# A change to a kernel

A Trainium2 kernel in raw Bass. Each change is traced through the code before it is run; then its result is given, and at the end why.

## The inputs

From the reference program:

~~~python
kernel_name = 'mk_xattn_ffn_d4_seqx_r4_7d67ff'
~~~

The reference program's inputs, by name, type and shape:

~~~text
x: float32 [8, 256, 256]
ctx_1024: float32 [8, 256, 256]
mask_BxS2_bk0: bool [8, 256]
L0_xattn_rms_scale: float32 [256]
L0_xattn_q_w: float32 [4, 256, 64]
L0_xattn_kv_w: float32 [2, 1, 256, 64]
L0_xattn_out_w: float32 [4, 64, 256]
L0_ffn_Wg: float32 [256, 8]
L0_ffn_W1: float32 [8, 256, 512]
L0_ffn_b1: float32 [8, 512]
L0_ffn_W2: float32 [8, 512, 256]
L0_ffn_b2: float32 [8, 256]
L1_xattn_Wq: float32 [256, 256]
L1_xattn_bq: float32 [256]
L1_xattn_Wk: float32 [256, 256]
L1_xattn_bk: float32 [256]
L1_xattn_Wv: float32 [256, 256]
L1_xattn_bv: float32 [256]
L1_xattn_Wo: float32 [256, 256]
L1_xattn_bo: float32 [256]
L1_ffn_gate_W: float32 [256, 8]
L1_ffn_gate_b: float32 [8]
L1_ffn_W1: float32 [8, 256, 512]
L1_ffn_b1: float32 [8, 512]
L1_ffn_W2: float32 [8, 512, 256]
L1_ffn_b2: float32 [8, 256]
L1_ffn_ln_gamma: float32 [256]
L1_ffn_ln_beta: float32 [256]
L2_xattn_ig_kernel: float32 [768, 4]
L2_xattn_ig_bias: float32 [4]
L2_xattn_fg_kernel: float32 [768, 4]
L2_xattn_fg_bias: float32 [4]
L2_xattn_outnorm_weight: float32 [4, 64]
L2_ffn_W_r: float32 [256, 256]
L2_ffn_W_k: float32 [256, 256]
L2_ffn_W_v: float32 [256, 256]
L2_ffn_mu_r: float32 [256]
L2_ffn_mu_k: float32 [256]
L3_xattn_Wq: float32 [256, 256]
L3_xattn_bq: float32 [256]
L3_xattn_Wk: float32 [256, 256]
L3_xattn_bk: float32 [256]
L3_xattn_Wv: float32 [256, 256]
L3_xattn_bv: float32 [256]
L3_xattn_Wo: float32 [256, 256]
L3_xattn_bo: float32 [256]
L3_ffn_router_w: float32 [8, 256]
L3_ffn_router_b: float32 [8]
L3_ffn_W: float32 [8, 256, 512]
L3_ffn_V: float32 [8, 256, 512]
L3_ffn_W_out: float32 [8, 512, 256]
~~~

## The kernel

This version passes the check below. Parts that the changes do not touch are left out, as marked.

~~~python
from contextlib import ExitStack
import numpy as np
import concourse.bass as bass
from concourse import mybir
F32 = mybir.dt.float32
BF16 = mybir.dt.bfloat16
I32 = mybir.dt.int32
U32 = mybir.dt.uint32
U8 = mybir.dt.uint8
ALU = mybir.AluOpType
ACT = mybir.ActivationFunctionType
AX = mybir.AxisListType
P = 128
B, S, D = 8, 256, 256
TPB = S // P
NT = B * TPB
DC = D // P
# ... lines 18 to 20 left out
R = 128
# ... lines 22 to 37 left out
    for sem in sems:
# ... lines 39 to 45 left out
    def sem(n):
        made.append(nc.alloc_semaphore(name + n))
        return made[-1]
# ... lines 49 to 85 left out
    def __init__(self, eng, sem, base=0):
        self.eng, self.sem, self.base, self.n = eng, sem, base, 0
# ... lines 88 to 96 left out
def after(eng, sem, count):
    if count > 0:
        eng.wait_ge(sem, count)
def mha_block(nc, G, ctx, sems, took, layer, ctx_t, rt, incoming=None):
    HEADS, DH = 16, D // 16
# ... lines 102 to 104 left out
    LAST = PAIRS * B
    X, PS, name = G.X, G.PS, layer + "_"
    w, vec, w_landed = G.weights["w_" + layer], G.weights["v_" + layer], G.landed[layer]
    sb = lambda n, shape, dt=F32: ctx.enter_context(nc.sbuf_tensor(name + n, shape, dt))
    sem = lambda n: sems(name + n)
    nbq = sb("nbq", [P, 2 * DC])
    q_scale = sb("q_scale", [P, 2])
    ctxT = sb("ctxT", [P, 2, DC, S])
    stats, moments = sb("stats", [P, NT, 6]), sb("moments", [P, NT, 2])
    var_eps, rstd = sb("var_eps", [P, NT]), sb("rstd", [P, NT])
    xn, xnT = sb("xn", [P, TPB, D]), sb("xnT", [P, DC, S])
# ... lines 116 to 127 left out
    xn_ready, xT_done, xnT_ready = sem("xn_ready"), sem("xT_done"), sem("xnT_ready")
    k_done, k_ready, q_done, q_ready = sem("k_done"), sem("k_ready"), sem("q_done"), sem("q_ready")
    v_done, v_ready = sem("v_done"), sem("v_ready")
# ... lines 131 to 139 left out
    ps_x, ps_q, ps_o, ps_m = PS[0], PS[1], PS[6], PS[7]
    ps_s, ps_t = [PS[2], PS[3]], [PS[4], PS[5]]
# ... lines 142 to 172 left out
    def scalar_program(act):
# ... lines 174 to 204 left out
        def outputs(g):
            act.wait_ge(pv_done, g + 1)
            after(act, oT_done, 2 * (g // 4))
            act.copy(oT[:, g % 4, :], ps_o[:, 0:S]).then_inc(oT_ready, 1)
# ... lines 209 to 234 left out
    def vector_program(vector):
# ... lines 236 to 272 left out
        def values(b):
            vector.wait_ge(v_done, b + 1)
            after(vector, pv_done, 4 * (b - 1))
            for i in range(TPB):
                ins = vector.tensor_tensor(vaug[:, b % 2, i, :, 0:DH],
                                           (ps_q if b else ps_o)[:, i * D:(i + 1) * D].rearrange("p (h v) -> p h v", v=DH),
                                           bv.rearrange("p (h v) -> p h v", v=DH), ALU.add)
            ins.then_inc(v_ready, 1)
# ... lines 281 to 336 left out
    def tensor_program(pe):
        ident = G.const("ident")
# ... lines 339 to 345 left out
        def project(i, source):
            for m in range(DC):
                for c in range(DC):
                    ins = pe.matmul(ps_q[:, m * S:(m + 1) * S], w[:, i, c, m * P:(m + 1) * P], source[:, c, :],
                                    start=c == 0, stop=c == DC - 1)
            return ins
        def project_k(b):
            pe.wait_ge(ctx_landed[b % 2], 16 * (b // 2 + 1))
            after(pe, q_ready, b + 1 if b else 0)
            project(1, ctxT[:, b % 2, :, :]).then_inc(k_done, 1)
# ... lines 356 to 367 left out
        def project_v(b):
            to = ps_q if b else ps_o
            if b:
                pe.wait_ge(k_ready, b + 1)
            after(pe, rt.counts_read, b - 3)
            for i in range(TPB):
                for c in range(DC):
                    ins = pe.matmul(to[:, i * D:(i + 1) * D], ctxT[:, b % 2, c, i * P:(i + 1) * P], w[:, 2, c, :],
                                    start=c == 0, stop=c == DC - 1)
            ins.then_inc(v_done, 1)
        def scores(u):
            t = u - BEHIND
            now, then = u < LAST, 0 <= t < LAST
# ... lines 381 to 415 left out
        def values(g):
            b, i = divmod(g, 4)
            pe.wait_ge(prob_ready, 4 * g + 4)
            if i == 0:
                pe.wait_ge(v_ready, b + 1)
            after(pe, oT_ready, g)
            for c in range(TPB):
                for j in range(4):
                    ins = pe.matmul(ps_o[32 * j:32 * j + VW, 0:S], vaug[:, b % 2, c, 4 * i + j, :],
                                    probT[:, (4 * g + j) % SLOTS, c, :], start=c == 0, stop=c == TPB - 1)
            ins.then_inc(pv_done, 1)
# ... lines 427 to 499 left out
SPARE = E * REGION
TOKENS = B * S
ROW = D + 8
TOK, TO, SHARE = D, D + 1, D + 2
LATER = 2 * ROW
class Dispatch:
    def __init__(self, nc, G, ctx, sems, name, layer, joint, capacity=None):
        sb = lambda n, shape, dt=F32: ctx.enter_context(nc.sbuf_tensor(name + n, shape, dt))
        sem = lambda n: sems(name + n)
# ... lines 509 to 519 left out
        self.before, self.ones = sb("before", [P, P], BF16), sb("ones", [P, P], BF16)
# ... lines 521 to 547 left out
        vector.tensor_copy(self.before[:, :], self.G.const("before"))
# ... lines 549 to 632 left out
        before, ones = self.before[:, :], self.ones[:, :]
# ... lines 634 to 666 left out
    def scatter(self, pool, b):
        pool.wait_ge(self.placed, b + 1)
        for t in (TPB * b, TPB * b + 1):
            for k in range(2):
                rows = self.G.rows[0 if self.joint or k == 0 else 1]
# ... lines 672 to 676 left out
    def rows(self, n):
        rows = self.G.rows[n]
        return rows.rearrange("(n k) d -> n (k d)", k=2) if n else rows
# ... lines 680 to 712 left out
def moe_block(nc, G, ctx, sems, took, name, rt, weights, biases, capacity=None, over_all=True, affine=None, out_rows=None, leaving=None):
# ... lines 714 to 717 left out
    X, PS = G.X, G.PS
    sb = lambda m, shape, dt=F32: ctx.enter_context(nc.sbuf_tensor(name + m, shape, dt))
    sem = lambda n: sems(name + n)
# ... lines 721 to 756 left out
    def combine(vector):
        for step in range(NT + 1):
            for behind, k in ((0, 0), (1, 1)):
# ... lines 760 to 766 left out
                vector.scalar_tensor_tensor(out=X[:, t, :], in0=took[:, t, k, :], scalar=share[:, k, t:t + 1],
                                            in1=X[:, t, :], op0=ALU.mult, op1=ALU.add).then_inc(added[k], 1)
    def sync_program(sync):
# ... lines 770 to 779 left out
        for p, at in enumerate(passes):
# ... lines 781 to 787 left out
            def tiles(e, lo, hi):
                sync.wait_ge(rt.padded[p][e], 16)
                rows = rows_of(sync, p, e) if e else first
                with sync.Fori(lo, hi) as j:
                    sync.wait_ge(at.xT_ready, PRIMED + j)
                    sync.dma_start(xt[:, 0:width[p]], rows(j)).then_inc(at.x_landed, 16)
            count = each_expert(ends, tiles)
            sync.wait_ge(at.xT_ready, PRIMED + count)
            sync.dma_start(xt[:, 0:width[p]], rt.rows(p)[0:R, :]).then_inc(at.x_landed, 16)
# ... lines 797 to 803 left out
        if out_rows is not None:
            for b in range(B):
                pair = slice(TPB * b, TPB * (b + 1))
                sync.wait_ge(added[1], TPB * (b + 1))
                sync.dma_start(out_rows[:, pair, :], X[:, pair, :]).then_inc(out_stored, 16)
# ... lines 809 to 811 left out
    def gpsimd_program(pool):
        for p, at in enumerate(passes):
            for i, k in enumerate((0, 1, 1)):
                at_row = 2 * TOKENS + (3 + 3 * p + i) * R
                pool.dma_start(G.yout[at_row:at_row + R, :], X[:, 0, :]).then_inc(at.stored[k], 16)
# ... lines 817 to 846 left out
    def scalar_program(act):
# ... lines 848 to 858 left out
        for p, at in enumerate(passes):
# ... lines 860 to 863 left out
            def expert(e, lo, hi):
# ... lines 865 to 871 left out
                with act.Fori(lo, hi) as j:
                    act.wait_ge(at.h_done, PRIMED + 2 * j + 1)
                    if GLU:
                        act.wait_ge(at.gated, PRIMED + j)
                        act.activation(gate[:, :, :].rearrange("p c r -> p (c r)"), ps_h[1][:, :],
                                       ACT.Sigmoid).then_inc(at.gate_ready, 1)
# ... lines 878 to 883 left out
    def vector_program(vector):
# ... lines 885 to 909 left out
            shares(vector.tensor_scalar(half[:, :], G.const("ident"), 0.5, None, ALU.mult))
        if not BOOST:
            vector.tensor_tensor(weight[:, :, :], rt.best[:, :, :], rt.best[:, :, 0:1].to_broadcast([P, NT, 8]),
                                 ALU.subtract).then_inc(shifted, 1)
# ... lines 914 to 1054 left out
def shared(nc, ctx, name):
    sems = semaphores(nc, ctx, name)
    return sems, ctx.enter_context(nc.sbuf_tensor(name + "took", [P, NT, 2, D], F32))
class Handed:
# ... lines 1059 to 1063 left out
    def load(self, eng, b):
        rows = self.yout[2 * S * b:2 * S * (b + 1), :].rearrange("(i p k) d -> p i (k d)", i=TPB, k=2)
        eng.dma_start(self.ring[:, b % 2, :, :, :].rearrange("p i k d -> p i (k d)"), rows).then_inc(self.landed[b % 2], 16)
# ... lines 1067 to 1078 left out
def l1(nc, G, a, handed):
    with ExitStack() as ctx:
        sems, took = shared(nc, ctx, "l1_")
        rt = Dispatch(nc, G, ctx, sems, "r1_", "route1", False)
        attend = mha_block(nc, G, ctx, sems, took, "mha1", a["ctxT"], rt, handed)
        experts = moe_block(nc, G, ctx, sems, took, "f1_", rt, (a["W1_1"], a["W2_1"]), (a["b1_1"], a["b2_1"]), affine=a["affine1"])
        in_one_block(nc, G.PS, rt, attend, experts)
def l3(nc, G, a):
    with ExitStack() as ctx:
        sems, took = shared(nc, ctx, "l3_")
        rt = Dispatch(nc, G, ctx, sems, "r3_", "route3", True, CAPACITY)
        attend = mha_block(nc, G, ctx, sems, took, "mha3", a["ctxT"], rt)
# ... lines 1091 to 1094 left out
def l0_attention(nc, G, ctx, sems, took, a, rt):
    HEADS, DH, HALF = 4, 64, 32
    RMS_EPS = 1e-6
    X, PS, name = G.X, G.PS, "a0_"
    sb = lambda n, shape, dt=F32: ctx.enter_context(nc.sbuf_tensor(name + n, shape, dt))
    sem = lambda n: sems(name + n)
# ... lines 1101 to 1109 left out
    xn, cn, xnT, cnT = (took[:, at, :, :] for at in range(12, 16))
# ... lines 1111 to 1120 left out
    xn_ready, cn_ready, xT_done, xnT_ready = sem("xn_ready"), sem("cn_ready"), sem("xT_done"), sem("xnT_ready")
    q_done, q_turned, q_ready = sem("q_done"), sem("q_turned"), sem("q_ready")
    k_done, k_turned, k_spread, k_ready = sem("k_done"), sem("k_turned"), sem("k_spread"), sem("k_ready")
    v_done, v_ready = sem("v_done"), sem("v_ready")
# ... lines 1125 to 1127 left out
    ps_x, ps_k, ps_o, ps_p, ps_s = PS[0], PS[1], PS[2], PS[3], PS[4:8]
    def sync_program(sync):
        def load(b, c):
            pair = slice(TPB * b, TPB * (b + 1))
            sync.dma_start(X[:, pair, :], G.x_rows[:, pair, :]).then_inc(x_in[b], 16)
# ... lines 1133 to 1152 left out
        for w_ in range(B + 1):
# ... lines 1154 to 1160 left out
    def scalar_program(act):
# ... lines 1162 to 1164 left out
        act.dma_start(mask[:, :, :].rearrange("p b s -> p (b s)"), a["kept"].to_broadcast([P, B * S])).then_inc(mask_in, 16)
# ... lines 1166 to 1173 left out
        def turned(b):
# ... lines 1175 to 1177 left out
            act.copy(cnT[:, :, :].rearrange("p c s -> p (c s)"), ps_k[:, :]).then_inc(xnT_ready, 1)
            act.copy(xnT[:, :, :].rearrange("p c s -> p (c s)"), ps_x[:, :]).then_inc(xnT_ready, 1)
# ... lines 1180 to 1183 left out
        def values(b):
            act.wait_ge(v_done, b + 1)
            after(act, pv_done, 2 * (b - 1))
            act.copy(v[:, b % 2, :, :].rearrange("p c v -> p (c v)"), ps_k[:, 0:TPB * DH]).then_inc(v_ready, 1)
# ... lines 1188 to 1211 left out
        for w_ in range(B + 1):
            now, more = w_ < B, w_ + 1 < B
# ... lines 1214 to 1238 left out
    def vector_program(vector):
        step = Chain(vector, chain_s)
# ... lines 1241 to 1282 left out
        def maximum(b, h):
            vector.wait_ge(s_done, HEADS * b + h + 1)
            vector.tensor_reduce(nmax[:, b % 2, h, :], ps_s[h][:, :].rearrange("p (i s) -> p i s", s=S),
                                 AX.X, ALU.min).then_inc(max_ready, 1)
# ... lines 1287 to 1311 left out
        for w_ in range(B + 1):
            now, more = w_ < B, w_ + 1 < B
# ... lines 1314 to 1342 left out
    def tensor_program(pe):
        ident = G.const("ident")
# ... lines 1345 to 1356 left out
        def project_k(b):
            pe.wait_ge(xnT_ready, 2 * b + 1)
            for c in range(DC):
                ins = pe.matmul(ps_k[:, 0:S], wk[:, c, :], cnT[:, c, :], start=c == 0, stop=c == DC - 1)
            ins.then_inc(k_done, 1)
        def project_q(b):
            pe.wait_ge(xnT_ready, 2 * b + 2)
# ... lines 1364 to 1374 left out
        def project_v(b):
            pe.wait_ge(k_ready, b + 1)
            for i in range(TPB):
                for c in range(DC):
                    ins = pe.matmul(ps_k[:, i * DH:(i + 1) * DH], cnT[:, c, i * P:(i + 1) * P], wv[:, c, :],
                                    start=c == 0, stop=c == DC - 1)
            ins.then_inc(v_done, 1)
        def scores(b):
# ... lines 1383 to 1385 left out
            for i in range(TPB):
                for part in (None, 0, 1):
                    for h in range(HEADS):
                        rows, to = slice(HALF * h, HALF * (h + 1)), ps_s[h][:, i * S:(i + 1) * S]
# ... lines 1390 to 1403 left out
        def values(b, j):
            pe.wait_ge(copied, HEADS * b + 2 * (j + 1))
            pe.wait_ge(v_ready, b + 1)
            after(pe, added, b)
            for c in range(TPB):
                for i in range(2):
                    ins = pe.matmul(ps_o[DH * i:DH * (i + 1), j * S:(j + 1) * S], v[:, b % 2, c, :], probT[:, 2 * j + i, c, :],
                                    start=c == 0, stop=c == TPB - 1)
            ins.then_inc(pv_done, 1)
# ... lines 1413 to 1439 left out
        for w_ in range(B + 1):
            now, more = w_ < B, w_ + 1 < B
# ... lines 1442 to 1469 left out
                route(w_ - 2, w_)
    return Programs(sync_program, gpsimd_program, scalar_program, vector_program, tensor_program)
def l2(nc, G, a):
# ... lines 1473 to 1478 stand in the diff
        sb = lambda n, shape, dt=F32: ctx.enter_context(nc.sbuf_tensor(name + n, shape, dt))
        sem = semaphores(nc, ctx, name)
        gates_w, gate_bias, out_gain = (G.weights[n] for n in ("gates_2", "gate_bias_2", "out_gain_2"))
        ctxT = sb("ctxT", [P, B, DC, S])
# ... lines 1483 to 1491 left out
        stats, moments = sb("stats", [P, 2, TPB, 6]), sb("moments", [P, B, TPB, 2])
        var_eps, rstd = sb("var_eps", [P, B, TPB]), sb("rstd", [P, B, TPB])
        f_stats, f_moments = sb("f_stats", [P, 2, TPB, 6]), sb("f_moments", [P, B, TPB, 2])
# ... lines 1495 to 1501 stand in the diff
        norm, small = sb("norm", [P, TPB, HEADS]), sb("small", [P, TPB, HEADS])
        total, root = sb("total", [P, TPB, HEADS]), sb("root", [P, TPB, HEADS])
        square, h = sb("square", [P, TPB, D]), sb("h", [P, TPB, D])
        fxn, fT, step_x = sb("fxn", [P, TPB, D]), sb("fT", [P, DC, S + 1]), sb("step_x", [P, DC, S])
        mixed, act_k = sb("mixed", [P, 2, DC, S]), sb("act_k", [P, DC, S])
        recep, out = sb("recep", [P, TPB, D]), sb("out", [P, TPB, D])
        ctx_in, w_in = [sem(f"ctx{b}_in") for b in range(B)], sem("w_in")
        laid, gates_summed = sem("laid"), sem("gates_summed")
        chain_s, act_s = sem("chain"), sem("act_steps")
# ... lines 1511 to 1517 stand in the diff
        decay_ready, cT_ready, pv_done = sem("decay_ready"), sem("cT_ready"), sem("pv_done")
        num_kept, sums_done, sums_kept, out_turned = sem("num_kept"), sem("sums_done"), sem("sums_kept"), sem("out_turned")
        sums_read, norm_ready, square_ready, total_ready, root_ready = sem("sums_read"), sem("norm_ready"), sem("square_ready"), sem("total_ready"), sem("root_ready")
        h_ready, gained, added = sem("h_ready"), sem("gained"), sem("added")
        f_var_ready, f_rstd_ready, fxn_ready = sem("f_var_ready"), sem("f_rstd_ready"), sem("fxn_ready")
        fT_done, fT_ready, k_mixed, r_mixed = sem("fT_done"), sem("fT_ready"), sem("k_mixed"), sem("r_mixed")
        k_done, relu_s, act_ready = sem("k_done"), sem("relu"), sem("act_ready")
        r_done, recep_ready = sem("r_done"), sem("recep_ready")
        v_done, out_ready, f_added = sem("v_done"), sem("out_ready"), sem("f_added")
        ps_x, ps_g, ps_s, ps_q, ps_o = PS[0], PS[1], PS[2:4], PS[4:6], PS[6:8]
        z_at, f_at, m_at, gT_at = (slice(0, 16), slice(16, 24), slice(24, 32), slice(128, 128 + S))
        by_tile = lambda ap: ap.rearrange("p (k n) -> p k n", k=TPB)
# ... lines 1530 to 1534 left out
        def _(sync):
# ... lines 1536 to 1540 left out
            for b in range(B):
                sync.dma_start(ctxT[:, b, :, :], a["ctxT"][b].rearrange("(c p) s -> p c s", p=P)).then_inc(ctx_in[b], 16)
# ... lines 1543 to 1547 left out
        def _(pool):
# ... lines 1549 to 1551 left out
            def z_add(b):
                pool.wait_ge(z_scaled, b + 1)
                z_ = fused[:, b % RING, :, :]
                pool.tensor_tensor(z_, z_, gamma[:, :].unsqueeze(1).to_broadcast([P, TPB, D]), ALU.mult).then_inc(z_gained, 1)
# ... lines 1556 to 1561 left out
            def normalize(b):
                root_of(b)
                pool.wait_ge(rstd_ready, b + 1)
                after(pool, xT_done, b - 1)
                for i in range(TPB):
# ... lines 1567 to 1581 stand in the diff
                                   G.mhalf(TPB * HEADS), ALU.pow).then_inc(root_ready, 1)
                pool.wait_ge(h_ready, b + 1)
                pool.tensor_tensor(h[:, :, :], h[:, :, :], out_gain[:, :].unsqueeze(1).to_broadcast([P, TPB, D]),
# ... lines 1585 to 1588 left out
            def f_add(b):
                pool.wait_ge(out_ready, b + 1)
                x = X[:, pair(b), :]
                pool.tensor_tensor(x, x, out[:, :, :], ALU.add).then_inc(f_added, 1)
# ... lines 1593 to 1596 left out
            z_root_of(1)
            z_add(1)
# ... lines 1599 to 1607 stand in the diff
                    normalize(w_ + 2)
                if w_ + 3 < B:
# ... lines 1610 to 1617 stand in the diff
            for i in (1, 0, 2):
                act.dma_start(w[:, i, :, :], a["w_mix"][i].rearrange("(c p) n -> p c n", p=P)).then_inc(w_in, 16)
            act.dma_start(mu[:, :, :].rearrange("p i c -> p (i c)"), a["mu_mix"]).then_inc(w_in, 16)
            def values_in(b):
                act.wait_ge(centred, b + 1)
                act.copy(v[:, pair(b), :].rearrange("p k d -> p (k d)"), ps_o[b % 2][:, :]).then_inc(v_ready, 1)
            def x_turned(b):
                act.wait_ge(xT_done, b + 1)
                after(act, qk_done, 2 * (b - 1))
                act.copy(xnT[:, b % 2, :, :].rearrange("p c s -> p (c s)"), ps_x[:, :]).then_inc(xnT_ready, 1)
            def softened(b):
                act.wait_ge(abs_ready, b + 1)
                act.activation(soft[:, :, :], soft[:, :, :], ACT.Exp, scale=-1.0).then_inc(act_s, 1)
                act.wait_ge(act_s, b + 1)
                act.activation(soft[:, :, :], soft[:, :, :], ACT.Ln, bias=1.0).then_inc(soft_ready, 1)
# ... lines 1633 to 1636 left out
            def decays(b, n):
                act.wait_ge(spread_done, 2 * b + n // 2 + 1)
                act.wait_ge(g_ready, b + 1)
                after(act, cT_ready, HEADS * (b - 1) + n + 1 if b else 0)
                for k, to, lo in BLOCKS:
                    ins = act.activation(decay[:, n, to:to + S - lo], ps_s[n % 2][:, to:to + S - lo], ACT.Exp,
                                         bias=g[:, b % 2, k, LINE * n:LINE * n + 1], scale=-1.0)
                ins.then_inc(decay_ready, 1)
# ... lines 1645 to 1652 left out
            def f_turned(b):
                act.wait_ge(fT_done, b + 1)
                after(act, r_mixed, b)
                act.copy(fT[:, :, 1:S + 1], ps_x[:, :].rearrange("p (c s) -> p c s", s=S)).then_inc(fT_ready, 1)
            def squared_relu(b):
# ... lines 1658 to 1670 stand in the diff
            values_in(1)
            values_in(2)
            softened(0)
# ... lines 1674 to 1702 stand in the diff
        def _(vector):
            step = Chain(vector, chain_s)
            def moments_of(of, stats_of, eps_of, ready, b, x=None):
                for i in range(TPB):
                    ins = vector.bn_stats(stats_of[:, b % 2, i, :], X[:, TPB * b + i, :] if x is None else x[:, i, :])
# ... lines 1708 to 1712 left out
            def z_mean_and_var(b):
                vector.wait_ge(fused_in[b % RING], 16 * (b // RING + 1))
                moments_of(z_moments, z_stats, z_var, z_ready, b, fused[:, b % RING, :, :])
# ... lines 1716 to 1724 left out
            def normalize(b):
                vector.wait_ge(rstd_ready, b + 1)
                for i in range(TPB):
                    ins = vector.tensor_scalar(xn[:, b % 2, i, :], X[:, TPB * b + i, :], moments[:, b, i, 0:1],
                                               rstd[:, b, i:i + 1], ALU.subtract, ALU.mult)
                ins.then_inc(first_ready, 1)
# ... lines 1731 to 1742 stand in the diff
                vector.wait_ge(soft_ready, b + 1)
                after(vector, summed, b)
                vector.scalar_tensor_tensor(out=lf[:, :, :], in0=z[:, :, HEADS:], scalar=0.0, in1=soft[:, :, :],
                                            op0=ALU.min, op1=ALU.subtract).then_inc(lf_ready, 1)
            def gains(b):
# ... lines 1748 to 1751 left out
                vector.tensor_copy(top[:, :, :], by_tile(ps_g[:, f_at])).then_inc(kept_f, 1)
                vector.wait_ge(kept_f, b + 1)
                vector.tensor_tensor(g[:, b % 2, :, lines], z[:, :, 0:HEADS], top[:, :, :], ALU.subtract).then_inc(g_ready, 1)
            def maxima(b):
# ... lines 1756 to 1758 left out
                vector.tensor_tensor_scan(m_rows[:, b % 2, :], zeros[:, :], ps_g[:, gT_at], -BEYOND, ALU.add, ALU.max).then_inc(m_ready, 1)
            def tops(b):
                vector.wait_ge(m_turned, b + 1)
                vector.wait_ge(g_ready, b + 1)
                vector.tensor_tensor(top[:, :, :], top[:, :, :], by_tile(ps_g[:, m_at]), ALU.add).then_inc(top_ready, 1)
            def weigh(b, n):
                vector.wait_ge(qk_done, 2 * b + n // 2 + 1)
                vector.wait_ge(decay_ready, HEADS * b + n + 1)
                after(vector, sums_done, b)
                vector.scalar_tensor_tensor(out=cT[:, n, :], in0=ps_q[n % 2][:, 0:S + P], scalar=DH ** -0.5, in1=decay[:, n, :],
                                            op0=ALU.mult, op1=ALU.mult).then_inc(cT_ready, 1)
            def keep_sums(b):
# ... lines 1771 to 1774 left out
                ins.then_inc(sums_kept, 1)
            def norms(b):
                vector.wait_ge(out_turned, b + 1)
                after(vector, total_ready, b)
                vector.tensor_copy(norm[:, :, :], by_tile(ps_o[0][:, 0:TPB * HEADS])).then_inc(sums_read, 1)
                vector.wait_ge(sums_read, b + 1)
                step(vector.scalar_tensor_tensor(out=norm[:, :, :], in0=norm[:, :, :], scalar=-1.0, in1=norm[:, :, :],
                                                 op0=ALU.mult, op1=ALU.max))
                vector.wait_ge(floor_ready, b + 1)
                vector.tensor_tensor(norm[:, :, :], norm[:, :, :], floor[:, b % 2, :, :], ALU.max).then_inc(norm_ready, 1)
                vector.wait_ge(norm_ready, b + 1)
                step(vector.tensor_scalar(norm[:, :, :], norm[:, :, :], 1e-6, None, ALU.add))
                step(vector.scalar_tensor_tensor(out=small[:, :, :], in0=norm[:, :, :], scalar=1e-6, in1=norm[:, :, :],
                                                 op0=ALU.mult, op1=ALU.mult))
                vector.wait_ge(square_ready, b + 1)
                after(vector, root_ready, b)
                step(vector.tensor_reduce(total[:, :, :].rearrange("p k n -> p (k n)"),
                                          square[:, :, :].rearrange("p k (h v) -> p (k h) v", v=DH), AX.X, ALU.add))
                vector.scalar_tensor_tensor(out=total[:, :, :], in0=total[:, :, :], scalar=1.0 / DH, in1=small[:, :, :],
                                            op0=ALU.mult, op1=ALU.add).then_inc(total_ready, 1)
# ... lines 1795 to 1800 left out
            def mix(b, i, done):
                if i:
                    vector.wait_ge(fT_ready, b + 1)
                    after(vector, r_mixed, b)
                    step(vector.tensor_tensor(step_x[:, :, :], fT[:, :, 1:S + 1], fT[:, :, 0:S], ALU.subtract))
                after(vector, k_done if i else r_done, b)
                for c in range(DC):
                    ins = vector.scalar_tensor_tensor(out=mixed[:, i, c, :], in0=step_x[:, c, :], scalar=mu[:, i, c:c + 1],
                                                      in1=fT[:, c, 0:S], op0=ALU.mult, op1=ALU.add)
                ins.then_inc(done, 1)
            def outputs(b):
# ... lines 1812 to 1818 stand in the diff
            vector.tensor_tensor(gates_w[:, 1, :, :], gates_w[:, 1, :, :], gates_w[:, 2, :, :], ALU.add).then_inc(gates_summed, 1)
            z_normalize(0)
            vector.memset(fT[:, :, 0:1], 0.0)
            vector.memset(zeros[:, :], 0.0)
            vector.memset(g[:, :, :, :], 0.0).then_inc(laid, 1)
            z_mean_and_var(1)
            mean_and_var(0)
            vector.tensor_copy(ident_b[:, :], G.const("ident"))
            vector.tensor_scalar(beyond[:, :], G.const("upto"), -BEYOND, BEYOND, ALU.mult, ALU.add).then_inc(laid, 1)
            normalize(0)
# ... lines 1829 to 1834 stand in the diff
            log_forget(0)
            normalize(1)
            gains(0)
# ... lines 1838 to 1879 stand in the diff
            def centre(b):
                pe.wait_ge(ctx_in[b], 16)
# ... lines 1882 to 1888 left out
            def turn(source):
                for c in range(DC):
                    for k in range(TPB):
                        ins = pe.transpose(ps_x[:, c * S + k * P:c * S + (k + 1) * P], source[:, k, c * P:(c + 1) * P], ident)
                return ins
            def turn_x(b):
# ... lines 1895 to 1913 stand in the diff
                pe.matmul(ps_g[:, at(0)], G.const("upto"), lf[:, 0, :], start=True, stop=True)
                pe.matmul(ps_g[:, at(1)], G.const("ones"), lf[:, 0, :], start=True, stop=False)
                pe.matmul(ps_g[:, at(1)], G.const("upto"), lf[:, 1, :], start=False, stop=True).then_inc(summed, 1)
            def turn_g(b):
                pe.wait_ge(g_ready, b + 1)
                for k in range(TPB):
                    ins = pe.transpose(ps_g[:, gT_at.start + k * P:gT_at.start + (k + 1) * P], g[:, b % 2, k, :], ident)
                ins.then_inc(gT_done, 1)
            def turn_m(b):
                pe.wait_ge(m_ready, b + 1)
                for k in range(TPB):
                    ins = pe.matmul(ps_g[:, m_at.start + HEADS * k:m_at.start + HEADS * (k + 1)],
                                    m_rows[:, b % 2, k * P:(k + 1) * P], ident[:, lines], start=True, stop=True)
                ins.then_inc(m_turned, 1)
            def spread(b, c):
# ... lines 1929 to 1936 stand in the diff
                            pe.matmul(ps_s[j][:, to:to + P], ident_b[:, :], beyond[:, :], start=True, stop=False)
                    for j in range(2):
                        line = slice(LINE * (2 * c + j), LINE * (2 * c + j + 1))
                        ins = pe.matmul(ps_s[j][:, to:to + P], G.const("first")[line, :], m_rows[line, b % 2, lo:lo + P],
                                        start=not masked, stop=True)
                ins.then_inc(spread_done, 1)
            def qk(b, c):
                after(pe, cT_ready, HEADS * b + 2 * c)
# ... lines 1945 to 1950 stand in the diff
                        ins = pe.matmul(ps_q[j][:, to:to + S - lo], ctxT[half, b, c, k * P:(k + 1) * P],
                                        xnT[half, b % 2, c, lo:S], start=True, stop=True)
                ins.then_inc(qk_done, 1)
            def values(b, c):
                pe.wait_ge(cT_ready, HEADS * b + 2 * (c + 1))
                after(pe, sums_read, b)
                for t, to, lo in ((0, 0, 0), (0, P, P), (1, P, S)):
                    for j in range(2):
                        n = 2 * c + j
                        ins = pe.matmul(ps_o[0][DH * j:DH * (j + 1), c * S + to:c * S + to + P], v[:, TPB * b + t, DH * n:DH * (n + 1)],
                                        cT[:, n, lo:lo + P], start=t == 0, stop=t == (to > 0))
                ins.then_inc(pv_done, 1)
            def sums(b):
                for k, t, lo in ((0, 0, 0), (1, 0, P), (1, 1, S)):
                    for n in range(HEADS):
                        ins = pe.matmul(ps_q[k][LINE * n:LINE * (n + 1), S + P:2 * S], G.const("ones")[:, 0:LINE],
                                        cT[:, n, lo:lo + P], start=t == 0, stop=t == k)
                ins.then_inc(sums_done, 1)
            def turn_out(b):
                pe.wait_ge(num_kept, b + 1)
                pe.wait_ge(sums_kept, b + 1)
                after(pe, h_ready, b)
                for k in range(TPB):
                    for c in range(DC):
                        pe.transpose(ps_o[1][:, k * D + c * P:k * D + (c + 1) * P], numT[:, c, k * P:(k + 1) * P], ident)
                for k in range(TPB):
                    ins = pe.matmul(ps_o[0][:, HEADS * k:HEADS * (k + 1)], sumT[:, k * P:(k + 1) * P], ident[:, lines],
                                    start=True, stop=True)
# ... lines 1979 to 1995 stand in the diff
                for k in range(TPB):
                    for c in range(DC):
                        ins = pe.matmul(to[:, k * D:(k + 1) * D], source[:, c, k * P:(k + 1) * P], w[:, i, c, :],
                                        start=c == 0, stop=c == DC - 1)
# ... lines 2000 to 2019 stand in the diff
            turn_g(0)
            centre(4)
            turn_m(0)
# ... lines 2023 to 2029 stand in the diff
                    qk(w_, 0)
                if w_ == 0:
# ... lines 2032 to 2062 stand in the diff
    def __init__(self, X, consts, PS):
        self.X, self.consts, self.PS = X, consts, PS
    def const(self, name):
        lo, hi = CONST[name]
        return self.consts[:, lo:hi]
    def mhalf(self, n):
        return self.const("half")[:, 0:n]
KEPT = {"att0": (("gain_att0", [DC]), ("wk_att0", [DC, P]), ("wv_att0", [DC, 64]), ("w_att0", [2, DC, D])),
# ... lines 2071 to 2077 stand in the diff
    x_rows = a["x"].rearrange("b (k p) d -> p (b k) d", p=P)
    out_rows = out.rearrange("b (k p) d -> p (b k) d", p=P)
    with ExitStack() as ctx:
        X = ctx.enter_context(nc.sbuf_tensor("X", [P, NT, D], F32))
        consts = ctx.enter_context(nc.sbuf_tensor("consts", [P, CONSTS], F32))
        PS = [ctx.enter_context(nc.psum_tensor(f"bank{i}", [P, 512], F32)) for i in range(8)]
# ... lines 2084 to 2086 left out
        for layer, parts in KEPT.items():
            G.landed[layer] = ctx.enter_context(nc.semaphore(f"weights_{layer}_landed"))
            for n, shape in parts:
                G.weights[n] = ctx.enter_context(nc.sbuf_tensor("kept_" + n, [P] + shape, F32))
        G.out_rows, G.out_written = out_rows, False
        G.rows = [nc.dram_tensor(f"rows{i}", ((i + 1) * (SPARE + 2 * R), ROW), F32, kind="Internal").ap() for i in range(2)]
        G.yout = nc.dram_tensor("yout", (2 * TOKENS + 9 * R, D), F32, kind="Internal").ap()
        G.x_rows, G.ctx_rows = x_rows, a["ctx"].rearrange("b (k p) d -> p (b k) d", p=P)
        def keep(eng, layer):
            for n, shape in KEPT[layer]:
                to, source = G.weights[n], a[n]
                if len(shape) == 3:
                    to, source = to[:, :, :, :].rearrange("p i c n -> p (i c) n"), source.rearrange("i (c p) n -> p (i c) n", p=P)
                elif len(shape) == 2:
                    to, source = to[:, :, :], source.rearrange("(c p) n -> p c n", p=P)
                else:
                    to = to[:, :]
                eng.dma_start(to, source).then_inc(G.landed[layer], 16)
# ... lines 2105 to 2107 left out
        with nc.Block() as block:
            @block.sync
            def _(sync):
                if not G.out_written:
                    sync.dma_start(out_rows, X[:, :, :]).then_inc(stored, 16)
# ... lines 2113 to 2154 left out
def kernel(**inputs):
# ... lines 2156 to 2159 left out
    rows = lambda a: np.broadcast_to(a.reshape(1, -1), (P, a.size))
    chunks = lambda a: T(a.reshape(-1, P))
    cat = lambda *a: np.ascontiguousarray(np.concatenate(a, axis=1))
    laid = {"x": i["x"], "consts": constants(), "ctx": i["ctx_1024"],
# ... lines 2164 to 2185 left out
    laid["w_att0"] = np.stack([wq.reshape(D, 4, 2, 32).transpose(0, 2, 1, 3).reshape(D, D), i["L0_xattn_out_w"].reshape(D, D)])
    laid["wk_att0"] = cat(wk, wk[:, 32:], wk[:, :32])
    laid["wv_att0"] = wv
# ... lines 2189 to 2195 stand in the diff
    nc = bacc.Bacc("TRN2", target_bir_lowering=False, num_devices=1)
    aps = {}
    for name, value in laid.items():
        laid[name] = np.ascontiguousarray(value)
# ... lines 2200 to 2204 left out
~~~

## The check

Each version is built for the chip and then run in the instruction-level simulator with its race detector on. The run must end, and the outputs must be finite and agree with the reference within bounds. A version can fail by a data race, a semaphore race, a deadlock, NaN or inf, wrong values, a read of memory that it has not written, or a refusal by the build. The simulator fills memory that was never written with NaN and refuses most reads of bytes that still belong to an earlier tile. The race detector takes semaphore waits and drains, with what follows from them, as order. Queue order serves between TensorE's matmuls and transposes, except in the row-tile case below; on another engine it does not order a compute instruction's write after an earlier compute instruction's read, whatever the distance. It also counts as data races, when nothing orders them, two engines on one PSUM bank and 32-partition quadrant, reads included; two matmuls from different row tiles of one tiling mode into one bank and quadrant; and two Pool instructions in which different Q7 cores both read or both write the same 16 partitions, the cores being counted from each operand's start partition. A wait on an engine's compute instruction covers its earlier compute instructions. Most reads of SBUF or PSUM bytes last written under another tensor's name are refused, padding included.

## Change 1, to the kernel above

~~~diff
--- before.py
+++ after.py
@@ -1473,6 +1473,7 @@
     HEADS, DH = 4, 64
     LINE = 32
     BEYOND = 2.0e38
+    LAG = 1
     RING = 3
     X, PS, name = G.X, G.PS, "l2_"
     with ExitStack() as ctx:
@@ -1495,7 +1496,7 @@
         f_var_eps, f_rstd = sb("f_var_eps", [P, B, TPB]), sb("f_rstd", [P, B, TPB])
         xn, xnT = sb("xn", [P, 2, TPB, D]), sb("xnT", [P, 2, DC, S])
         z, soft, lf = sb("z", [P, TPB, 2 * HEADS]), sb("soft", [P, TPB, HEADS]), sb("lf", [P, TPB, HEADS])
-        zeros = sb("zeros", [P, S])
+        zeros, z_rows = sb("zeros", [P, S]), sb("z_rows", [2 * HEADS, S])
         g, m_rows = sb("g", [P, 2, TPB, P]), sb("m_rows", [P, 2, S])
         top, floor = sb("top", [P, TPB, HEADS]), sb("floor", [P, 2, TPB, HEADS])
         decay, cT = sb("decay", [P, HEADS, S + P]), sb("cT", [P, HEADS, S + P])
@@ -1511,7 +1512,7 @@
         centred, v_ready = sem("centred"), sem("v_ready")
         var_ready, rstd_ready, xn_ready = sem("var_ready"), sem("rstd_ready"), sem("xn_ready")
         first_ready, xT_done, xnT_ready = sem("first_ready"), sem("xT_done"), sem("xnT_ready")
-        gates_done, abs_ready, soft_ready, lf_ready = sem("gates_done"), sem("abs_ready"), sem("soft_ready"), sem("lf_ready")
+        gates_done, rows_ready, z_turned, abs_ready, soft_ready, lf_ready = sem("gates_done"), sem("rows_ready"), sem("z_turned"), sem("abs_ready"), sem("soft_ready"), sem("lf_ready")
         summed, g_ready, gT_done, m_ready = sem("summed"), sem("g_ready"), sem("gT_done"), sem("m_ready")
         m_turned, kept_f, top_ready, floor_ready = sem("m_turned"), sem("kept_f"), sem("top_ready"), sem("floor_ready")
         spread_done, qk_done = sem("spread_done"), sem("qk_done")
@@ -1567,15 +1568,9 @@
                     ins = pool.tensor_scalar(xn[:, b % 2, i, :], X[:, TPB * b + i, :], moments[:, b, i, 0:1],
                                              rstd[:, b, i:i + 1], ALU.subtract, ALU.mult)
                 ins.then_inc(xn_ready, 1)
-            def f_normalize(b):
+            def f_root(b):
                 pool.wait_ge(f_var_ready, b + 1)
                 pool.tensor_tensor(f_rstd[:, b, :], f_var_eps[:, b, :], G.mhalf(TPB), ALU.pow).then_inc(f_rstd_ready, 1)
-                pool.wait_ge(f_rstd_ready, b + 1)
-                after(pool, fT_done, b)
-                for i in range(TPB):
-                    ins = pool.tensor_scalar(fxn[:, i, :], X[:, TPB * b + i, :], f_moments[:, b, i, 0:1],
-                                             f_rstd[:, b, i:i + 1], ALU.subtract, ALU.mult)
-                ins.then_inc(fxn_ready, 1)
             def finish(b):
                 pool.wait_ge(total_ready, b + 1)
                 pool.tensor_tensor(root[:, :, :].rearrange("p k n -> p (k n)"), total[:, :, :].rearrange("p k n -> p (k n)"),
@@ -1599,9 +1594,9 @@
             z_root_of(2)
             root_of(1)
             z_add(2)
-            for w_ in range(B + 2):
-                if 0 < w_ <= B:
-                    f_normalize(w_ - 1)
+            for w_ in range(B + LAG):
+                if w_ >= LAG:
+                    f_root(w_ - LAG)
                 if w_ + 3 < B:
                     z_root_of(w_ + 3)
                 if w_ + 2 < B:
@@ -1610,8 +1605,8 @@
                     z_add(w_ + 3)
                 if w_ < B:
                     finish(w_)
-                if w_ >= 2:
-                    f_add(w_ - 2)
+                if w_ >= LAG:
+                    f_add(w_ - LAG)
             pool.wait_ge(f_added, B)
         @block.scalar
         def _(act):
@@ -1658,13 +1653,13 @@
                 act.wait_ge(k_done, b + 1)
                 after(act, v_done, b)
                 k = act_k[:, :, :].rearrange("p c s -> p (c s)")
-                act.activation(k, ps_x[:, :], ACT.Relu).then_inc(relu_s, 1)
+                act.activation(k, ps_s[0][:, :], ACT.Relu).then_inc(relu_s, 1)
                 act.wait_ge(relu_s, b + 1)
                 act.activation(k, k, ACT.Square).then_inc(act_ready, 1)
             def receptance(b):
                 act.wait_ge(r_done, b + 1)
                 after(act, out_ready, b)
-                act.activation(recep[:, :, :].rearrange("p k d -> p (k d)"), ps_s[0][:, :], ACT.Sigmoid).then_inc(recep_ready, 1)
+                act.activation(recep[:, :, :].rearrange("p k d -> p (k d)"), ps_s[1][:, :], ACT.Sigmoid).then_inc(recep_ready, 1)
             act.wait_ge(laid, 1)
             values_in(0)
             x_turned(0)
@@ -1674,29 +1669,24 @@
             values_in(3)
             values_in(4)
             x_turned(1)
-            for w_ in range(B + 2):
+            for w_ in range(B + LAG):
                 now, more = w_ < B, w_ + 1 < B
                 if now:
-                    decays(w_, 0)
-                    decays(w_, 1)
-                if w_ == 0:
-                    for b in range(5, B):
-                        values_in(b)
-                if w_ >= 2:
-                    squared_relu(w_ - 2)
-                if now:
-                    decays(w_, 2)
-                    decays(w_, 3)
+                    for n in range(HEADS):
+                        decays(w_, n)
                     least(w_)
+                if w_ >= LAG:
+                    f_turned(w_ - LAG)
                 if more:
                     softened(w_ + 1)
-                if w_ >= 2:
-                    receptance(w_ - 2)
                 if now:
                     sums_out(w_)
+                if w_ >= LAG:
+                    squared_relu(w_ - LAG)
+                if now:
                     squares(w_)
-                if 0 < w_ <= B:
-                    f_turned(w_ - 1)
+                if w_ >= LAG:
+                    receptance(w_ - LAG)
                 if w_ + 2 < B:
                     x_turned(w_ + 2)
         @block.vector
@@ -1731,12 +1721,22 @@
             def f_mean_and_var(b):
                 vector.wait_ge(added, b + 1)
                 moments_of(f_moments, f_stats, f_var_eps, f_var_ready, b)
+            def f_normalize(b):
+                vector.wait_ge(f_rstd_ready, b + 1)
+                after(vector, fT_done, b)
+                for i in range(TPB):
+                    ins = vector.tensor_scalar(fxn[:, i, :], X[:, TPB * b + i, :], f_moments[:, b, i, 0:1],
+                                             f_rstd[:, b, i:i + 1], ALU.subtract, ALU.mult)
+                ins.then_inc(fxn_ready, 1)
+            def gate_rows(b):
+                vector.wait_ge(gates_done, b + 1)
+                after(vector, z_turned, b)
+                vector.tensor_scalar(z_rows[:, :], ps_g[0:2 * HEADS, gT_at], gate_bias[0:2 * HEADS, 0:1], None, ALU.add).then_inc(rows_ready, 1)
             def gates_in(b):
-                vector.wait_ge(gates_done, b + 1)
+                vector.wait_ge(z_turned, b + 1)
                 after(vector, g_ready, b)
                 after(vector, lf_ready, b)
-                step(vector.tensor_tensor(z[:, :, :], by_tile(ps_g[:, z_at]),
-                                          gate_bias[:, :].unsqueeze(1).to_broadcast([P, TPB, 2 * HEADS]), ALU.add))
+                step(vector.tensor_copy(z[:, :, :], by_tile(ps_g[:, z_at])))
                 vector.scalar_tensor_tensor(out=soft[:, :, :], in0=z[:, :, HEADS:], scalar=-1.0, in1=z[:, :, HEADS:],
                                             op0=ALU.mult, op1=ALU.max).then_inc(abs_ready, 1)
             def log_forget(b):
@@ -1812,7 +1812,7 @@
                 vector.wait_ge(v_done, b + 1)
                 vector.wait_ge(recep_ready, b + 1)
                 after(vector, f_added, b)
-                vector.tensor_tensor(out[:, :, :].rearrange("p k d -> p (k d)"), ps_s[1][:, :],
+                vector.tensor_tensor(out[:, :, :].rearrange("p k d -> p (k d)"), ps_q[0][:, :],
                                      recep[:, :, :].rearrange("p k d -> p (k d)"), ALU.mult).then_inc(out_ready, 1)
             z_mean_and_var(0)
             vector.wait_ge(G.landed["mlstm"], 16 * 3)
@@ -1829,6 +1829,7 @@
             z_normalize(1)
             z_mean_and_var(2)
             vector.wait_ge(laid, 2)
+            gate_rows(0)
             gates_in(0)
             z_normalize(2)
             mean_and_var(1)
@@ -1838,42 +1839,46 @@
             maxima(0)
             tops(0)
             vector.wait_ge(w_in, 16 * 4)
-            for w_ in range(B + 2):
+            for w_ in range(B + LAG):
                 now, more = w_ < B, w_ + 1 < B
+                if w_ >= LAG:
+                    f_mean_and_var(w_ - LAG)
                 if now:
                     weigh(w_, 0)
                     weigh(w_, 1)
-                if 0 < w_ <= B:
-                    f_mean_and_var(w_ - 1)
-                if w_ + 3 < B:
-                    z_mean_and_var(w_ + 3)
+                if w_ >= LAG:
+                    f_normalize(w_ - LAG)
                 if more:
+                    gate_rows(w_ + 1)
                     gates_in(w_ + 1)
                 if w_ + 2 < B:
                     mean_and_var(w_ + 2)
+                if w_ + 3 < B:
+                    z_mean_and_var(w_ + 3)
                 if now:
                     weigh(w_, 2)
                     weigh(w_, 3)
+                if w_ >= LAG:
+                    mix(w_ - LAG, 1, k_mixed)
+                if more:
+                    log_forget(w_ + 1)
+                if w_ >= LAG:
+                    mix(w_ - LAG, 0, r_mixed)
                 if w_ + 3 < B:
                     z_normalize(w_ + 3)
                 if more:
-                    log_forget(w_ + 1)
                     gains(w_ + 1)
                 if now:
                     keep_sums(w_)
+                    norms(w_)
                 if more:
                     maxima(w_ + 1)
-                if now:
-                    norms(w_)
-                if w_ >= 2:
-                    outputs(w_ - 2)
                 if now:
                     scale(w_)
                 if more:
                     tops(w_ + 1)
-                if 0 < w_ <= B:
-                    mix(w_ - 1, 1, k_mixed)
-                    mix(w_ - 1, 0, r_mixed)
+                if w_ >= LAG:
+                    outputs(w_ - LAG)
         @block.tensor
         def _(pe):
             ident = G.const("ident")
@@ -1895,19 +1900,23 @@
                 pe.wait_ge(first_ready, min(b + 1, 2))
                 after(pe, xn_ready, b - 1)
                 after(pe, xnT_ready, b)
-                after(pe, fT_ready, b - 2)
-                after(pe, relu_s, b - 3)
+                after(pe, fT_ready, b - 1 - LAG)
                 turn(xn[:, b % 2, :, :]).then_inc(xT_done, 1)
             def gates(b):
                 pe.wait_ge(xnT_ready, b + 1)
                 pe.wait_ge(ctx_in[b], 16)
                 after(pe, top_ready, b)
+                for i, source in ((1, ctxT[:, b, :, :]), (0, xnT[:, b % 2, :, :])):
+                    for c in range(DC):
+                        ins = pe.matmul(ps_g[0:2 * HEADS, gT_at], gates_w[:, i, c, :], source[:, c, :],
+                                        start=i == 1 and c == 0, stop=i == 0 and c == DC - 1)
+                ins.then_inc(gates_done, 1)
+            def turn_z(b):
+                pe.wait_ge(rows_ready, b + 1)
                 for k in range(TPB):
-                    for i, source in ((1, ctxT[:, b, :, :]), (0, xnT[:, b % 2, :, :])):
-                        for c in range(DC):
-                            ins = pe.matmul(ps_g[:, 2 * HEADS * k:2 * HEADS * (k + 1)], source[:, c, k * P:(k + 1) * P],
-                                            gates_w[:, i, c, :], start=i == 1 and c == 0, stop=i == 0 and c == DC - 1)
-                ins.then_inc(gates_done, 1)
+                    ins = pe.transpose(ps_g[:, 2 * HEADS * k:2 * HEADS * (k + 1)], z_rows[:, k * P:(k + 1) * P],
+                                       ident[0:2 * HEADS, 0:2 * HEADS])
+                ins.then_inc(z_turned, 1)
             def sum_up(b):
                 pe.wait_ge(lf_ready, b + 1)
                 at = lambda k: slice(f_at.start + HEADS * k, f_at.start + HEADS * (k + 1))
@@ -1929,8 +1938,8 @@
                 pe.wait_ge(m_ready, b + 1)
                 after(pe, decay_ready, HEADS * b + 2 * c)
                 if c == 0:
-                    after(pe, recep_ready, b - 2)
-                    after(pe, out_ready, b - 2)
+                    after(pe, relu_s, b - LAG)
+                    after(pe, recep_ready, b - LAG)
                 for to, lo, masked in ((0, 0, True), (P, P, False), (S, P, True)):
                     if masked:
                         for j in range(2):
@@ -1945,6 +1954,7 @@
                 if c == 0:
                     pe.wait_ge(xnT_ready, b + 1)
                     after(pe, sums_kept, b)
+                    after(pe, out_ready, b - LAG)
                 for k, to, lo in BLOCKS:
                     for j in range(2):
                         half = slice(DH * j, DH * (j + 1))
@@ -1979,17 +1989,16 @@
                 ins.then_inc(out_turned, 1)
             def turn_f(b):
                 pe.wait_ge(fxn_ready, b + 1)
-                pe.wait_ge(xnT_ready, min(b + 3, B))
+                pe.wait_ge(xnT_ready, min(b + 2 + LAG, B))
                 after(pe, fT_ready, b)
-                after(pe, relu_s, b)
                 turn(fxn).then_inc(fT_done, 1)
             def project_k(b):
                 pe.wait_ge(k_mixed, b + 1)
-                pe.wait_ge(xnT_ready, min(b + 4, B))
-                pe.wait_ge(fT_ready, b + 1)
+                pe.wait_ge(decay_ready, HEADS * min(b + 1 + LAG, B))
+                after(pe, relu_s, b)
                 for m in range(DC):
                     for c in range(DC):
-                        ins = pe.matmul(ps_x[:, m * S:(m + 1) * S], w[:, 1, c, m * P:(m + 1) * P], mixed[:, 1, c, :],
+                        ins = pe.matmul(ps_s[0][:, m * S:(m + 1) * S], w[:, 1, c, m * P:(m + 1) * P], mixed[:, 1, c, :],
                                         start=c == 0, stop=c == DC - 1)
                 ins.then_inc(k_done, 1)
             def project(to, source, i):
@@ -2000,20 +2009,21 @@
                 return ins
             def project_r(b):
                 pe.wait_ge(r_mixed, b + 1)
-                pe.wait_ge(decay_ready, HEADS * min(b + 3, B))
                 after(pe, recep_ready, b)
-                project(ps_s[0], mixed[:, 0, :, :], 0).then_inc(r_done, 1)
+                project(ps_s[1], mixed[:, 0, :, :], 0).then_inc(r_done, 1)
             def project_v(b):
                 pe.wait_ge(act_ready, b + 1)
-                pe.wait_ge(decay_ready, HEADS * min(b + 3, B))
+                pe.wait_ge(cT_ready, HEADS * min(b + 1 + LAG, B))
                 after(pe, out_ready, b)
-                project(ps_s[1], act_k, 2).then_inc(v_done, 1)
+                pe.wait_ge(sums_kept, min(b + 1 + LAG, B))
+                project(ps_q[0], act_k, 2).then_inc(v_done, 1)
             centre(0)
             turn_x(0)
             pe.wait_ge(gates_summed, 1)
             pe.wait_ge(laid, 1)
             gates(0)
             centre(1)
+            turn_z(0)
             centre(2)
             sum_up(0)
             centre(3)
@@ -2023,7 +2033,7 @@
             turn_x(1)
             pe.wait_ge(w_in, 16 * 4)
             pe.wait_ge(laid, 2)
-            for w_ in range(B + 2):
+            for w_ in range(B + LAG):
                 now, more = w_ < B, w_ + 1 < B
                 if now:
                     spread(w_, 0)
@@ -2032,31 +2042,34 @@
                     for b in range(5, B):
                         centre(b)
                     pe.wait_ge(v_ready, B)
-                if w_ >= 2:
-                    project_k(w_ - 2)
                 if more:
                     gates(w_ + 1)
                 if now:
                     spread(w_, 1)
+                if more:
+                    turn_z(w_ + 1)
+                if now:
                     qk(w_, 1)
                     values(w_, 0)
-                if w_ >= 2:
-                    project_r(w_ - 2)
-                if more:
-                    sum_up(w_ + 1)
+                if w_ >= LAG:
+                    turn_f(w_ - LAG)
                 if now:
                     values(w_, 1)
                     sums(w_)
-                if more:
-                    turn_g(w_ + 1)
-                if w_ >= 2:
-                    project_v(w_ - 2)
+                if w_ >= LAG:
+                    project_k(w_ - LAG)
                 if now:
                     turn_out(w_)
                 if more:
+                    sum_up(w_ + 1)
+                if w_ >= LAG:
+                    project_r(w_ - LAG)
+                if more:
+                    turn_g(w_ + 1)
+                if w_ >= LAG:
+                    project_v(w_ - LAG)
+                if more:
                     turn_m(w_ + 1)
-                if 0 < w_ <= B:
-                    turn_f(w_ - 1)
                 if w_ + 2 < B:
                     turn_x(w_ + 2)
 class Shared:
@@ -2071,7 +2084,7 @@
         "route0": (("w_route0", [DC, E]), ("b_route0", [E])),
         "mha1": (("w_mha1", [4, DC, D]), ("v_mha1", [4 * DC + 2 * D])),
         "route1": (("w_route1", [DC, E]), ("b_route1", [E])),
-        "mlstm": (("gates_2", [3, DC, 8]), ("gate_bias_2", [8]), ("out_gain_2", [D])),
+        "mlstm": (("gates_2", [3, DC, 8]), ("gate_bias_2", [1]), ("out_gain_2", [D])),
         "mha3": (("w_mha3", [4, DC, D]), ("v_mha3", [4 * DC + 2 * D])),
         "route3": (("w_route3", [DC, E]), ("b_route3", [E]))}
 def build(nc, a, out):
@@ -2189,7 +2202,8 @@
     laid["gain_att0"] = chunks(i["L0_xattn_rms_scale"])
     laid["kept"] = i["mask_BxS2_bk0"].reshape(1, -1)
     laid["gates_2"] = np.concatenate([i[f"L2_xattn_{m}_kernel"].reshape(3, D, 4) for m in ("ig", "fg")], axis=2)
-    laid["gate_bias_2"] = rows(np.concatenate([i["L2_xattn_ig_bias"], i["L2_xattn_fg_bias"]]))
+    laid["gate_bias_2"] = np.zeros((P, 1), np.float32)
+    laid["gate_bias_2"][0:8, 0] = np.concatenate([i["L2_xattn_ig_bias"], i["L2_xattn_fg_bias"]])
     laid["out_gain_2"] = rows(i["L2_xattn_outnorm_weight"])
     laid["w_mix"] = np.stack([T(i["L2_ffn_W_" + m]) for m in "rkv"])
     laid["mu_mix"] = cat(chunks(i["L2_ffn_mu_r"]), chunks(i["L2_ffn_mu_k"]))
~~~

### Trace

1. The hunks in order.
 - `LAG = 1`: the follow-up stage of a batch runs one trip later instead of two.
 - `z_rows` [8, 256] F32 is added in SBUF: 1024 bytes per partition.
 - Semaphores `rows_ready` and `z_turned` are added.
 - Pool: `f_normalize` becomes `f_root`; the loop runs `B + LAG` = 9 trips; `f_add` is at `w_ - 1`.
 - Scalar: `squared_relu` reads `ps_s[0]` and `receptance` reads `ps_s[1]`; the loop is rewritten.
 - Vector: gains `f_normalize` and `gate_rows`; `gates_in` copies from `ps_g[:, z_at]`; `outputs` reads `ps_q[0]`; the loop is reordered.
 - Tensor: `gates` writes `ps_g[0:8, gT_at]`; `turn_z` is new; waits change in `turn_x`, `spread`, `qk`, `turn_f`, `project_k`, `project_r` and `project_v`; the loop is reordered.
 - `gate_bias_2` becomes [P, 1], both in `KEPT` and in the host data.

2. New operands. The matmul `ps_g[0:2 * HEADS, gT_at]` has 8 stationary columns (`gates_w[:, i, c, :]`) and a moving operand of 256 columns, at ps_g columns 128 to 383, within one bank. The four matmuls form one group: start at i=1, c=0 and stop at i=0, c=1. The transpose takes [8, 128] with an 8 by 8 identity into 8 columns. `gate_bias_2` has shape [1], so `keep` takes its last branch, and the host array is (128, 1). All are legal.

3. Does `gate_rows` read bias or PSUM too early? Before `gate_rows(0)` stands `vector.wait_ge(G.landed["mlstm"], 16 * 3)`, and three parts of that layer are loaded. `gate_rows` itself waits on `gates_done`, and `turn_z` waits on `rows_ready`. `gates_in` waits on `z_turned`. The next write of bank ps_g, `sum_up(0)`, waits on `lf_ready`, which comes after `gates_in` on the vector chain through `abs_ready` and `soft_ready`. Between these, `centre(1)` and `centre(2)` use other banks as far as `values_in` shows (`ps_o[b % 2]`). The prologue's gate chain closes.

4. Later trips of ps_g. `gates(b)` overwrites gT_at after `after(pe, top_ready, b)`. `tops(b-1)` waits on `m_turned`, and `turn_m` waits on `m_ready`, which is the end of the `maxima` read. The old transposed g has then been consumed. `z_rows` is rewritten after `after(vector, z_turned, b)`. Nothing is open here.

5. The LAG cycle. At vector trip 1, `f_mean_and_var(0)` waits `added >= 1`, from batch 0's finish in trip 0. `f_root(0)` on Pool follows in trip 1, after which `f_normalize(0)` continues. `fxn_ready` feeds `turn_f(0)` in tensor trip 1, whose `xnT_ready >= min(0+3, 8)` = 3 needs `x_turned(2)`, at the end of scalar trip 0. Then `f_turned(0)`, `mix`, `project_k(0)`, `squared_relu(0)`, `project_v(0)`, `outputs(0)` and `f_add(0)` follow within the trip. On this path the orders agree. The lines of `finish` that raise `added` are left out.

6. Banks of the feed-forward. `project_k(0)` writes `ps_s[0]` after `decay_ready >= 4 * 2` = 8, when both batches' decays have been read. `spread(2, 0)` waits `relu_s >= 1` and `recep_ready >= 1`. `project_v(0)` writes `ps_q[0]` after `cT_ready >= 8` and `sums_kept >= 2`, and `qk(2, 0)` waits `out_ready >= 1`. The moved banks have their waits.

7. The removed scalar lines. The old loop held
 `if w_ == 0: for b in range(5, B): values_in(b)`
 and the new loop has `for n in range(HEADS): decays(w_, n)` and `least(w_)` in that place. Where do batches 5, 6 and 7 now get their `values_in`? The scalar prologue calls `values_in(0)`, then (1), (2), (3) and (4), followed by `x_turned(1)`. No added line in the diff calls `values_in` again. The remaining scalar loop, fully printed, holds decays, least, f_turned, softened, sums_out, squared_relu, squares, receptance and x_turned.

8. Who still needs those calls? The tensor loop's trip 0 keeps, unaltered,
 `for b in range(5, B): centre(b)` and `pe.wait_ge(v_ready, B)` with B = 8.
 `v_ready` is raised by one in `values_in`: `act.copy(v[:, pair(b), :]...).then_inc(v_ready, 1)`. Five calls bring it to 5. The wait wants 8. The printed programs of the other engines show no other increment, and the vector and Pool loops have no call of that kind.

9. Could anything else free TensorE? Trip 0 runs `spread(0, 0)`, `qk(0, 0)`, then this block. The inner waits of `centre` are left out, but the printed `v_ready` wait alone stops the queue. After it, `gates(1)`, `spread(0, 1)` and the rest never issue. Scalar finishes `decays(0, 0)` and `decays(0, 1)`, then `decays(0, 2)` waits `spread_done >= 2`, and only `spread(0, 0)` has run, giving 1. Vector passes `weigh(0, 0)` and `weigh(0, 1)`, then `gate_rows(1)` waits `gates_done >= 2`, which stands at 1. Pool stops in `finish(0)` on `total_ready`. All of them are stuck.

10. Weighing. The gate chain, the moved banks and the one-trip lag hold in the printed lines, so no race is met before trip 0 of the tensor loop. The lost `values_in(5..7)` leaves `v_ready` at 5 against a wait for 8 on every schedule. The forecast is a deadlock in the first trip of the main loop of `l2`.

Verdict before the run: it deadlocks (chance of passing: 3 in 100).

### Result

The version deadlocked.

~~~text
DeadlockException: Deadlock detected!
simulate(): machine quiescent with 23 timeline(s) still parked — deadlock:
  The program has branches, so an instruction said to be still to come may never run.
  Core 0: PE is stuck at I-13459 (Matmult, kernel.py:1891): l2_v_ready (Sem131) is 5 and must be >= 6. Everything found on this core that adds to it has run; ACT I-12120 (TensorCopy, kernel.py:1618) is the last in program order.
  Core 0: SP is stuck at I-11923 (DMACopy, kernel.py:1539): l2_z_added (Sem116) is 3 and must be >= 4. PL I-11962 (TensorTensor, kernel.py:1559) would add 1, but comes 6 instructions after I-11952, where PL is stuck; 4 more instructions would add to it.
  Core 0: DVE is stuck at I-12568 (EventSemaphore, just before kernel.py:1734): l2_gates_done (Sem138) is 1 and must be >= 2. PE I-13470 (Matmult, kernel.py:1911) would add 1, but comes 9 in
~~~

## Trying a fix

Steps 7 to 9 found the fault: PE needs l2_v_ready >= 6 and has 5. Scalar must call values_in(5..7) before decays(0, 2). A second cycle is likely: turn_out awaits keep_sums, behind gains, whose left-out wait likely needs sum_up, behind turn_out. The patch moves sum_up.

~~~diff
--- before.py
+++ after.py
@@ -1675,4 +1675,7 @@
                     for n in range(HEADS):
                         decays(w_, n)
+                        if w_ == 0 and n == 1:
+                            for b in range(5, B):
+                                values_in(b)
                     least(w_)
                 if w_ >= LAG:
@@ -2059,8 +2062,8 @@
                 if w_ >= LAG:
                     project_k(w_ - LAG)
+                if more:
+                    sum_up(w_ + 1)
                 if now:
                     turn_out(w_)
-                if more:
-                    sum_up(w_ + 1)
                 if w_ >= LAG:
                     project_r(w_ - LAG)
~~~

Three calls bring v_ready to 8 before scalar needs the second spread. sum_up(w_ + 1) then depends on log_forget(w_ + 1), which stands before gains and keep_sums, so turn_out no longer holds up its own input. Bank waits are unchanged and cover the printed uses. The remaining risk is a left-out wait or a race later in the one-trip lag that the early deadlock hid; a pass is more likely than not. Chance of passing: 80 in 100.

The patched version passed the check.

The patched version passed the simulator's check; it was not run on a chip. Restoring the three `values_in` calls cures the missing increments. The run does not show that the `sum_up` move was needed: neither hunk was run alone, and the try guessed at the left-out wait in `gains`. That move gives up issuing `turn_out` ahead of `sum_up`; placing `keep_sums(w_)` before `gains(w_ + 1)` is another possible place to mend.

## Why change 1 failed

A wait for at least a count can pass only if enough increments exist, and enough of them do not stand behind the wait itself. The first half comes from the code and the message: before the change, the scalar loop's `if w_ == 0:` block supplied the last three `v_ready` increments, between `decays(w_, 1)` and `decays(w_, 2)`.

The second half concerns the order of queues. Before the change, `sum_up(w_ + 1)` stood ahead of `turn_out(w_)` on TensorE, so `gains(w_ + 1)` could run before `keep_sums(w_)` without closing a cycle. That the changed order would deadlock is likely, since the wait in `gains` is not printed.

A chip would hang on the missing increments too, since the Trainium skill's page on debugging hangs lists unsatisfiable semaphore waits as a cause.

The trace in hindsight. Steps 7 and 8 decided it: five `values_in` calls remain against later waits for more.

Step 10 names a wait other than the one met: "`v_ready` at 5 against a wait for 8". PE stopped earlier, at a Matmult needing 6, likely in `centre(7)`; the wait for 8 is not reached. Step 9 had noted that the inner waits of `centre` are left out.

On Pool, step 9 is contradicted: "Pool stops in `finish(0)` on `total_ready`". In the loop `z_add(3)` precedes `finish(0)`, and PL is stuck before the add that would bring `l2_z_added` to 4. Likely it waits in `z_root_of(3)`, whose body is not printed. The DVE claim, `gates_done` at 1 against 2, is confirmed.

Step 5 is likely too generous: "On this path the orders agree" does not weigh `sum_up(w_ + 1)`, moved behind `turn_out(w_)`, against `gains(w_ + 1)`, which stands before `keep_sums(w_)` on the vector queue. The patched version's pass bears out steps 3, 4 and 6, and the rest of step 5 with `sum_up` moved, for the simulator only.

To carry over. When a loop on one engine is rewritten, list each one-off block it loses and recount the semaphore's remaining increments against every wait that another engine keeps, here five `values_in` calls against a wait for `B`. Then trace each reordered pair of calls across the queues for a cycle that the first stop would hide.
